# A change to a kernel

A Trainium2 kernel in Tile. Each change is traced through the code before it is run; then its result is given, and at the end why.

## The inputs

From the reference program:

~~~python
kernel_name = 'mk_conv_preact_d4_conv_nchw128_4a3cc7'
~~~

The reference program's inputs, by name, type and shape:

~~~text
x: float32 [8, 128, 64, 64]
L0_conv_conv_w: float32 [64, 64, 3, 3]
L0_conv_conv_b: float32 [64]
L0_conv_expand_w: float32 [64, 128]
L0_conv_concat_w: float32 [128, 64]
L0_conv_concat_b: float32 [64]
L0_conv_ln_g: float32 [64]
L0_conv_ln_b: float32 [64]
L0_conv_in_w: float32 [64, 256]
L0_conv_in_b: float32 [256]
L0_conv_conv1d_w: float32 [3, 128]
L0_conv_conv1d_b: float32 [128]
L0_conv_xproj_w: float32 [128, 36]
L0_conv_dt_w: float32 [4, 128]
L0_conv_dt_b: float32 [128]
L0_conv_A_log: float32 [128, 16]
L0_conv_D_ssm: float32 [128]
L0_conv_out_w: float32 [128, 64]
L0_conv_out_b: float32 [64]
L1_conv_w_down: float32 [128, 128, 9]
L1_conv_w_up: float32 [128, 128, 9]
L1_conv_w_right: float32 [128, 128, 9]
L1_conv_w_left: float32 [128, 128, 9]
L2_conv_w1: float32 [128, 128, 5, 1]
L2_conv_w3: float32 [128, 1, 3, 1]
L2_conv_w4: float32 [128, 3, 1, 8]
L3_conv_offset_w: float32 [27, 128, 3, 3]
L3_conv_offset_b: float32 [27]
L3_conv_dcn_w: float32 [128, 128, 3, 3]
L3_conv_dcn_b: float32 [128]
L3_conv_gamma: float32 [128]
L3_conv_beta: float32 [128]
~~~

## The kernel

This version passes the check below. Parts that the changes do not touch are left out, as marked.

~~~python
from contextlib import ExitStack
import numpy as np
import concourse.bass as bass
import concourse.tile as tile
from concourse import mybir
from concourse._compat import with_exitstack
from concourse.masks import make_identity
F32 = mybir.dt.float32
I32 = mybir.dt.int32
AF = mybir.ActivationFunctionType
ALU = mybir.AluOpType
PSUM = bass.MemoryType.PSUM
DRAM = bass.MemoryType.DRAM
P = 128
B, C, H, W = 8, 128, 64, 64
HW = H * W
NB2 = B // 2
GC, D, DI, N, R, KC = 64, 64, 128, 16, 4, 3
T = 512
TR = T // W
NCH = HW // T
KK = 9
SIDE = H + 3
SX = W + 4
NT = HW // P
@with_exitstack
def conv_preact_kernel(ctx: ExitStack, tc: tile.TileContext, a: dict, out: bass.AP):
    nc = tc.nc
    x_in = a["x"].rearrange("b c h w -> b c (h w)")
    y_out = out.rearrange("b c h w -> b c (h w)")
    const = ctx.enter_context(tc.tile_pool(name="const", bufs=1))
    dram = ctx.enter_context(tc.tile_pool(name="dram", bufs=1, space=DRAM))
    ident = const.tile([P, P], F32, name="ident")
    make_identity(nc, ident)
    gmat = const.tile([P, P], F32, name="gmat")
    nc.gpsimd.memset(gmat, 0.25)
    gview = gmat.rearrange("p (g q) -> p g q", q=4)
    nc.gpsimd.affine_select(
        out=gview, in_=gview, pattern=[[-4, 32], [0, 4]], compare_op=ALU.is_ge,
        fill=0.0, base=0, channel_multiplier=1,
    )
    nc.gpsimd.affine_select(
        out=gview, in_=gview, pattern=[[4, 32], [0, 4]], compare_op=ALU.is_ge,
        fill=0.0, base=3, channel_multiplier=-1,
    )
    eps = const.tile([P, 1], F32, name="eps")
    nc.gpsimd.memset(eps, 1e-5)
    x1d = [dram.tile([C, HW], F32, name=f"x1d{b}") for b in range(B)]
    x2d = [dram.tile([C, HW], F32, name=f"x2d{b}") for b in range(B)]
    od = [dram.tile([C, HW], F32, name=f"od{b}") for b in range(B)]
    x3d = [dram.tile([C, HW], F32, name=f"x3d{b}") for b in range(B)]
    tables = [dram.tile([SIDE * SX, 2 * C], F32, name=f"table{b}") for b in range(B)]
    mid = [dram.tile([P // 2, T], F32, name=f"bcd{i}") for i in range(2)], [
        [[dram.tile([DI, T], F32, name=f"{n}d{i}{h}") for n in ("dt", "u")] for h in range(2)] for i in range(2)
    ]
    norm1 = const.tile([P, B, 2], F32, name="norm1")
    A, Z = range(NB2), range(NB2, B)
    norm2 = const.tile([P, B, 2], F32, name="norm2")
    st = const.tile([P, B * NCH, 6], F32, name="bn_st")
    xp = ctx.enter_context(tc.tile_pool(name="x", bufs=1))
    w1 = ctx.enter_context(tc.tile_pool(name="l1", bufs=2))
    X = xp.tile([P, HW, NB2], F32, name="X")
    layer0(tc, a, ident, gmat, x_in, x1d, mid, norm1, Layer1First(tc, a, w1, x1d, norm1, X))
    with tc.tile_pool(name="l2w", bufs=1) as wp, tc.tile_pool(name="l2", bufs=2) as w2, tc.tile_pool(
        name="l3", bufs=2
    ) as w3, tc.tile_pool(name="l12ps", bufs=1, space=PSUM) as p2, tc.tile_pool(
        name="l3ps", bufs=2, space=PSUM
    ) as p3, tc.tile_pool(name="l3pr", bufs=1, space=PSUM) as pr, tc.manual_schedule():
        bank = p2.tile([P, T], F32, name="ps_l1")
# ... lines 70 to 73 left out
        first = add(lambda: w3.tile([P, Layer3.G3 * 4 * C], F32, tag="got", name="x_got", bufs=6), 4, A)
        for _ in range(NCH):
# ... lines 76 to 78 left out
        N = two.TICKS
# ... lines 80 to 84 left out
        def spread(thread, steps, first, last):
            ahead.append((thread, steps, first, last))
        spread(first, 3 * NCH, 0, 12)
        for i in range(NB2):
# ... lines 89 to 93 left out
        spread(add(lambda: w1.tile([P, T], F32, name="x1", bufs=3), 1, Z), NB2 * NCH, L1Z, L1R)
# ... lines 95 to 99 left out
        for n in range(min(plans), (B + 1) * N):
# ... lines 101 to 110 left out
            if l1:
                next(step)
            for f in plans.pop(n, ()):
                f()
            for k, (thread, steps, first, last) in enumerate(ahead):
                while first <= n and taken.get(k, 0) < -(-steps * min(n + 1 - first, last - first) // (last - first)):
                    taken[k] = taken.get(k, 0) + 1
                    next(thread)
        while three.late:
            three.tick()
        finish(tc, a, eps, od, x3d, y_out, st, const, kept, three.kept, X.rearrange("p n b -> p (n b)"))
def layer0(tc, a, ident, gmat, x_in, x1d, mid, norm1, layer1):
    nc = tc.nc
    bcd, dtu = mid
    CH = 2 * T
    CR = CH // W
    NCK = HW // CH
    with ExitStack() as ctx:
        wp = ctx.enter_context(tc.tile_pool(name="l0w", bufs=1))
        w2 = ctx.enter_context(tc.tile_pool(name="l0", bufs=2))
        pu = ctx.enter_context(tc.tile_pool(name="l0u", bufs=1, space=PSUM))
        pb = ctx.enter_context(tc.tile_pool(name="l0b", bufs=2, space=PSUM))
        py = ctx.enter_context(tc.tile_pool(name="l0y", bufs=1, space=PSUM))
        pl = ctx.enter_context(tc.tile_pool(name="l01", bufs=1, space=PSUM))
        pg = ctx.enter_context(tc.tile_pool(name="l0g", bufs=2, space=PSUM))
        def load(name, shape, *parts):
            t = wp.tile(shape, F32, name=name)
            for sl, src in parts:
                nc.sync.dma_start(t[sl], src)
            return t
        ALL, LO, HI = slice(0, P), slice(0, 64), slice(64, P)
        both = lambda src: ((LO, src), (HI, src))
        expand_t = load("expand_t", [P, D], (ALL, a["expand_t"]))
        concat_w = load("concat_w", [P, D], (ALL, a["concat_w"]))
# ... lines 145 to 153 left out
        c1_rows = w2.tile([P, KC * DI], F32, tag="xz", name="c1_rows", bufs=1)
# ... lines 155 to 163 left out
        with tc.manual_schedule():
            nc.scalar.preload_act_table_set("exp_and_others")
            nc.vector.tensor_add(out_b, out_b, concat_b)
            eps = wp.tile([P, 1], F32, name="eps0")
            nc.gpsimd.memset(eps, 1e-5)
            def ps_g(name):
                return pg.tile([P, T], F32, tag="g", name=name)
            avg = wp.tile([P, P], F32, name="avg")
            nc.gpsimd.memset(avg, 0.0)
            nc.gpsimd.memset(avg[LO, 0:D], 1.0 / D)
            nc.gpsimd.memset(avg[HI, D:P], 1.0 / D)
            ps = ps_g("ps_ec")
            nc.tensor.matmul(ps[LO, 0:D], lhsT=expand_t, rhs=concat_w, start=True, stop=True)
            ec = wp.tile([D, D], F32, name="ec")
            nc.vector.tensor_copy(ec, ps[LO, 0:D])
            row = wp.tile([D, 1], F32, name="row")
            nc.vector.reduce_sum(row, ec, axis=mybir.AxisListType.X)
            nc.vector.tensor_scalar_mul(row, row, -1.0 / D)
            ecc = wp.tile([D, D], F32, name="ecc")
# ... lines 183 to 185 left out
            cbc = wp.tile([P, 1], F32, name="cbc")
# ... lines 187 to 194 left out
            w_k = wp.tile([P, KC, DI], F32, name="w_k")
# ... lines 196 to 198 left out
            b_xc = wp.tile([DI, KC], F32, name="b_xc")
            nc.vector.tensor_copy(b_xc[:, 0:1], c1_w[:, 2:3])
            for i in (1, 2):
                nc.vector.tensor_add(b_xc[:, i : i + 1], b_xc[:, i - 1 : i], c1_w[:, 2 - i : 3 - i])
            nc.vector.tensor_scalar(b_xc, b_xc, in_b[:, 0:1], c1_b, ALU.mult, ALU.add)
            ps = ps_g("ps_dt")
            nc.tensor.matmul(ps[:, 0:DI], lhsT=xdt_t, rhs=dt_w, start=True, stop=True)
            w_dt = wp.tile([DI, DI], F32, name="w_dt")
# ... lines 207 to 209 left out
            m_y = wp.tile([P, 4, 32], F32, name="m_y")
            nc.gpsimd.memset(m_y, 0.0)
            nc.vector.reduce_sum(
                m_y[:, 0, 0:8], ident.rearrange("p (n d) -> p d n", d=8), axis=mybir.AxisListType.X
# ... lines 214 to 216 left out
            def norm_product(mv, gm, name):
                ps = ps_g("ps_gn")
                nc.tensor.matmul(ps[:, 0:1], lhsT=gmat, rhs=mv[:, 0:1], start=True, stop=True)
                nc.vector.tensor_copy(gm, ps[:, 0:1])
                dm = w2.tile([P, 3], F32, name=f"{name}_dm")
                nc.vector.tensor_sub(dm[:, 0:1], mv[:, 0:1], gm)
                nc.vector.scalar_tensor_tensor(
                    dm[:, 1:2], dm[:, 0:1], dm[:, 0:1], mv[:, 1:2], ALU.mult, ALU.add
                )
                ps = ps_g("ps_gv")
# ... lines 227 to 231 left out
            S = {}
            events = {}
            variances = []
            def logs(halves):
                for e, ln in halves:
                    nc.scalar.activation(ln, e, AF.Ln, bias=1.0)
                for v, _ in variances:
                    nc.scalar.activation(v, v, AF.Ln, bias=eps)
                nc.scalar.preload_act_table_set("exp_and_others")
                for v, rs in variances:
                    nc.scalar.activation(rs, v, AF.Exp, scale=-0.5)
                variances.clear()
            def at(when, what):
                events.setdefault(when, []).append(what)
            def plan_stats(b, t0):
                st = w2.tile([P, 8, 6], F32, name="st0")
                def part(i):
                    xs = w2.tile([P, T], F32, name="x_st", bufs=3)
                    nc.sync.dma_start(xs, x_in[b][:, i * T : (i + 1) * T])
                    at_next = lambda: nc.vector.bn_stats(st[:, i, :], xs)
                    return at_next
                def done():
                    mv = w2.tile([P, 2], F32, name="mv0")
                    nc.vector.bn_aggr(mv, st.rearrange("p a s -> p (a s)"))
                    gm = w2.tile([P, 1], F32, name="gm0")
                    rs = w2.tile([P, 1], F32, name="rs0")
                    variances.append((norm_product(mv, gm, "n0"), rs))
                    norm0[b] = gm, rs
                for i in range(8):
# ... lines 261 to 264 left out
            def plan_chunk(c):
# ... lines 266 to 272 left out
                def load_x():
                    s["xr"] = w2.tile([P, CR + 2, W], F32, name="xr", bufs=1)
                    nc.sync.dma_start(
                        s["xr"][:, first : first + n_rows, :], x_in[b].rearrange("p (r w) -> p r w", w=W)[:, lo:hi, :]
                    )
                def normalize():
                    gm, rs = norm0[b]
                    s["xn"] = w2.tile([P, CR + 2, W], F32, name="xn", bufs=3)
                    sl = slice(first, first + n_rows)
                    nc.vector.tensor_scalar(s["xn"][:, sl, :], s["xr"][:, sl, :], gm, rs, ALU.subtract, ALU.mult)
                def half_x(h, rows=LO):
                    return s["xn"][rows, 1 + 8 * h : 9 + 8 * h, :].rearrange("p r w -> p (r w)")
                def t_product():
                    ps = ps_g("ps_t")
                    for h, sl in enumerate((LO, HI)):
                        nc.tensor.matmul(ps[sl, :], lhsT=ecc, rhs=half_x(h), start=True, stop=True)
                    s["tc"] = w2.tile([P, T], F32, name="tcen", bufs=1)
                    s["sq"] = w2.tile([P, T], F32, name="sq", bufs=1)
                    nc.scalar.activation(s["sq"], ps, AF.Square, bias=cbc)
                    nc.scalar.activation(s["tc"], ps, AF.Identity, bias=cbc)
                def t_var():
                    ps = ps_g("ps_var")
                    nc.tensor.matmul(ps, lhsT=avg, rhs=s["sq"], start=True, stop=True)
                    nc.scalar.copy(s["sq"], ps)
                    variances.append((s["sq"], s["sq"]))
                def t_norm():
                    q = s["q"] = w2.tile([P, KC - 1 + T], F32, name="q")
                    if g == 0:
                        nc.gpsimd.memset(q[LO, 0 : KC - 1], 0.0)
                    nc.gpsimd.tensor_mul(q[:, KC - 1 :], s["tc"], s["sq"])
                def t_edge():
                    q = s["q"]
                    if g:
                        nc.scalar.copy(q[LO, 0 : KC - 1], S[c - 1]["q"][HI, T:])
                    nc.scalar.copy(q[HI, 0 : KC - 1], q[LO, T:])
                def xs_product():
                    s["xz"] = w2.tile([DI, 6, T], F32, name="xz", bufs=1)
                    pss = [ps_g("ps_x") for _ in range(2)]
                    for k in range(KC):
                        for ps, sl in zip(pss, (LO, HI)):
# ... lines 313 to 315 left out
                            )
                    for h, ps in enumerate(pss):
                        edge = KC - 1 if g == 0 and h == 0 else 0
                        x = s["xz"][:, h]
                        nc.scalar.activation(x[:, edge:], ps[:, edge:], AF.Identity, bias=b_xc[:, 2:3])
                        for i in range(edge):
                            nc.scalar.activation(
                                x[:, i : i + 1], ps[:, i : i + 1], AF.Identity, bias=b_xc[:, i : i + 1]
                            )
                def z_product():
                    pss = [ps_g("ps_z") for _ in range(2)]
                    for ps, sl in zip(pss, (LO, HI)):
                        nc.tensor.matmul(ps, lhsT=in_w[sl, DI:], rhs=s["q"][sl, KC - 1 :], start=True, stop=True)
                    for h, ps in enumerate(pss):
                        nc.scalar.activation(s["xz"][:, 2 + h], ps, AF.Identity, bias=in_b[:, 1:2])
                def silu():
                    act = w2.tile([DI, 4, T], F32, name="act")
                    nc.scalar.activation(act, s["xz"][:, 0:4], AF.Silu)
                    nc.scalar.preload_act_table_set("exp_and_others")
                    s["xc"], s["zs"] = act[:, 0:2], act[:, 2:4]
                def v_product(h):
                    if h == 0:
                        s["e"], s["rv"], s["w"] = (s["xz"][:, 2 * i : 2 * i + 2] for i in range(3))
                    ps = ps_g("ps_v")
                    nc.tensor.matmul(ps, lhsT=w_dt, rhs=s["xc"][:, h], start=True, stop=True)
                    nc.scalar.activation(s["e"][:, h], ps, AF.Abs, bias=dt_b)
                    nc.scalar.activation(s["rv"][:, h], ps, AF.Relu, bias=dt_b)
                def v_exp():
                    nc.scalar.activation(s["e"], s["e"], AF.Exp, scale=-1.0)
                def v_round():
                    nc.vector.tensor_scalar(s["w"], s["e"], 1.0, 1.0, ALU.add, ALU.subtract)
                def v_rest():
                    nc.gpsimd.tensor_sub(s["w"], s["e"], s["w"])
                def v_log():
                    logs([(s["e"], s["e"])])
                def v_sum(h):
                    w, dt = s["w"][:, h], s["rv"][:, h]
                    nc.gpsimd.tensor_add(w, w, s["e"][:, h])
                    nc.gpsimd.tensor_add(dt, w, dt)
                    nc.gpsimd.tensor_mul(w, dt, s["xc"][:, h])
                def v_store(h):
                    for k, t in enumerate((s["rv"], s["w"])):
                        nc.sync.dma_start(dtu[c % 2][h][k], t[:, h])
                def bc_product():
                    ps = ps_g("ps_bc")
                    for h in range(2):
                        nc.tensor.matmul(
                            ps[32 * h : 32 * h + 32], lhsT=xproj_w[:, R:], rhs=s["xc"][:, h], start=True, stop=True
                        )
                    bc = w2.tile([2 * 2 * N, T], F32, name="bc_n", bufs=1)
                    nc.scalar.copy(bc, ps[0 : 2 * 2 * N])
                    nc.sync.dma_start(bcd[c % 2], bc)
                def bc_spread(h):
                    b_in = s["b_in"] = w2.tile([P, T], F32, tag="tcen", name="b_in", bufs=1)
                    s["C", h] = w2.tile([P, T], F32, name="C")
                    for i, t in enumerate((b_in, s["C", h])):
                        at = 32 * h + N * i
                        nc.sync.dma_start(t, bcd[c % 2][at : at + N, :].unsqueeze(1).to_broadcast([N, 8, T]))
                def b_copy(h):
                    s["B", h] = pb.tile([P, T], F32, name="ps_b")
                    nc.scalar.copy(s["B", h], s["b_in"])
                def y_gate(h):
                    y = s["y", h] = w2.tile([DI, T], F32, name="y")
                    nc.vector.scalar_tensor_tensor(y, s["xc"][:, h], d_ssm, s["ps_y", h], ALU.mult, ALU.add)
                def y_mul(h):
                    y = s["y", h]
                    nc.gpsimd.tensor_mul(y, y, s["zs"][:, h])
                taps = [4] + [k for k in range(9) if k != 4]
                def conv_taps(ks):
                    if 4 in ks:
                        s["ps_c"] = ps_g("ps_c")
                        s["res"] = w2.tile([P, 2, T], F32, name="res", bufs=1)
                    for k in ks:
                        dy, dx = k // 3 - 1, k % 3 - 1
                        for h, sl in enumerate((HI, LO)):
                            q0 = r0 + 8 * h
                            o0, o1 = max(0, -(q0 + dy)), min(TR, H - q0 - dy)
# ... lines 393 to 399 left out
                    if taps[-1] in ks:
                        for h, sl in enumerate((HI, LO)):
                            nc.scalar.activation(
                                s["res"][HI, h], s["ps_c"][sl], AF.Relu, bias=conv_b[sl]
                            )
                def y_product():
                    ps = ps_g("ps_o")
                    for h, sl in enumerate((LO, HI)):
                        nc.tensor.matmul(ps[sl], lhsT=ec, rhs=half_x(h), start=True, stop=False)
                    for h, sl in enumerate((LO, HI)):
                        nc.tensor.matmul(ps[sl], lhsT=out_w, rhs=s["y", h], start=False, stop=True)
                    for h, sl in enumerate((LO, HI)):
                        nc.scalar.activation(s["res"][LO, h], ps[sl], AF.Relu, bias=out_b[sl])
                def out_load(h):
                    s["xo", h] = w2.tile([P, T], F32, tag="x_st", name="x_o", bufs=3)
                    at = g * CH + h * T
                    nc.sync.dma_start(s["xo", h], x_in[b][:, at : at + T])
                def out_add(h):
                    res = s["res"][:, h]
                    nc.gpsimd.tensor_add(res, res, s["xo", h])
                def out_store(h):
                    at = g * CH + h * T
                    nc.sync.dma_start(x1d[b][:, at : at + T], s["res"][:, h])
                def out_stats():
                    if g == 0:
                        s["st"] = w2.tile([P, 8, 6], F32, name="st1")
                    else:
                        s["st"] = S[c - 1]["st"]
                    for h in range(2):
                        nc.vector.bn_stats(s["st"][:, 2 * g + h, :], s["res"][:, h])
                def out_norm():
                    mv = w2.tile([P, 2], F32, name="mv1")
                    nc.vector.bn_aggr(mv, s["st"].rearrange("p a s -> p (a s)"))
                    variances.append((norm_product(mv, norm1[:, b, 0:1], "n1"), norm1[:, b, 1:2]))
                def also(f, *args):
                    return lambda: f(*args)
                at(t0 - 33, load_x)
                at(t0 - 27, normalize)
                at(t0 - 26, t_product)
                at(t0 - 25, t_var)
                if c == 0:
                    at(t0 - 39, also(logs, []))
                    at(t0 - 23, also(logs, []))
                at(t0 - 22, t_norm)
                at(t0 - 20, t_edge)
                at(t0 - 16, xs_product)
                at(t0 - 15, z_product)
                for h in range(2):
                    at(t0 - 12, also(v_product, h))
                    at(t0 - 7 + 4 * h, also(v_sum, h))
                    at(t0 - 6 + 4 * h, also(v_store, h))
                    at(t0 - 5 + 8 * h, also(bc_spread, h))
                    at(t0 - 2 + 8 * h, also(b_copy, h))
                    at(t0 + 10 + 8 * h, also(y_gate, h))
                    at(t0 + 11 + 8 * h, also(y_mul, h))
                at(t0 - 13, silu)
                at(t0 - 9, bc_product)
                at(t0 - 11, v_exp)
                at(t0 - 10, v_round)
                at(t0 - 9, v_rest)
                at(t0 - 8, v_log)
                for i, ks in enumerate((taps[0:3], taps[3:5], taps[5:7], taps[7:9])):
                    at(t0 + 12 + i, also(conv_taps, ks))
                at(t0 + 20, y_product)
                for h in range(2):
                    at(t0 + 18 + h, also(out_load, h))
                    at(t0 + 21 + h, also(out_add, h))
                    at(t0 + 22 + h, also(out_store, h))
                at(t0 + 24, out_stats)
                if g == NCK - 1:
                    at(t0 + 28, out_norm)
            def where(i):
                return i // 16, i // 8 % 2, i // 2 % 4, 2 * (i % 2)
            steps = {}
            def spread(i, k, t):
                c, h, r, j0 = where(i)
                for j in (0, 1):
                    d = 32 * (j0 + j) + 8 * r
                    src = dtu[c % 2][h][k][d : d + 8, :]
                    nc.sync.dma_start(t[:, j], src.unsqueeze(0).to_broadcast([N, 8, T]))
            def step_dt(i):
                steps[i] = {"da": w2.tile([P, 2, T], F32, name="da", bufs=5)}
                spread(i, 0, steps[i]["da"])
            def step_u(i):
                steps[i]["hb"] = w2.tile([P, 2, T], F32, name="hb", bufs=6)
                spread(i, 1, steps[i]["hb"])
            def step_decay(i):
                _, _, r, j0 = where(i)
                da = steps[i]["da"]
                for j in (0, 1):
                    nc.scalar.activation(da[:, j], da[:, j], AF.Exp, scale=a_neg[:, r, j0 + j : j0 + j + 1])
            def step_scan(i):
                c, h, r, j0 = where(i)
                s, st = S[c], steps[i]
                if r == 0 and j0 == 0:
                    s["carry", h] = w2.tile([P, 4, 4], F32, name="carry")
                hb = st["hb"]
                ub = pu.tile([P, 2, T], F32, name="ps_ub")
                nc.vector.tensor_mul(ub, hb, s["B", h].unsqueeze(1).to_broadcast([P, 2, T]))
                for j in (0, 1):
                    if h:
                        start = s["carry", 0][:, r, j0 + j : j0 + j + 1]
                    elif c % NCK:
                        start = S[c - 1]["carry", 1][:, r, j0 + j : j0 + j + 1]
                    else:
                        start = 0.0
                    nc.vector.tensor_tensor_scan(
                        hb[:, j, :], st["da"][:, j, :], ub[:, j, :], start, ALU.mult, ALU.add
                    )
            def step_carry(i):
                c, h, r, j0 = where(i)
                nc.gpsimd.tensor_copy(S[c]["carry", h][:, r, j0 : j0 + 2], steps[i]["hb"][:, :, T - 1])
            def step_weigh(i):
                c, h, r, j0 = where(i)
                hb = steps[i]["hb"]
                nc.gpsimd.tensor_mul(hb, hb, S[c]["C", h].unsqueeze(1).to_broadcast([P, 2, T]))
            def round_sum(i):
                c, h, r, _ = where(i)
                if r == 0:
                    S[c]["ps_y", h] = py.tile([DI, T], F32, name="ps_y")
                for j in range(4):
                    nc.tensor.matmul(
                        S[c]["ps_y", h][32 * j : 32 * j + 32, :],
                        lhsT=m_y[:, r, :],
                        rhs=steps[i + j // 2]["hb"][:, j % 2, :],
                        start=(r == 0), stop=(r == 3),
                    )
            n_steps = 16 * total
            layer1.begin(16 * NCK, n_steps // 2 + 38, pl.tile([P, T], F32, name="ps_l1"))
# ... lines 529 to 532 left out
            for i in range(min(events), n_steps + 60):
# ... lines 534 to 544 left out
                if 0 <= i - 1 < n_steps:
                    step_carry(i - 1)
                    step_weigh(i - 1)
                for what in events.pop(i, ()):
                    what()
                layer1.products(i)
            layer1.rest()
            logs([])
def run(thread):
    for _ in thread:
        pass
class Layer1First:
    def __init__(self, tc, a, wp, x1d, norm1, X):
        self.tc, self.a, self.wp, self.x1d, self.norm1, self.X = tc, a, wp, x1d, norm1, X
    def begin(self, batch, first, bank):
        ps = bank[:, 0 : W * NB2].rearrange("p (w b) -> p w b", b=NB2)
        self.steps = propagate(self.tc, self.a, self.wp, ps, self.X)
        self.batch, self.first = batch, first
        self.loads, self.open = {}, False
        for i in range(NB2):
            self.loads[batch * (i + 1) + 26] = load_x(self.tc, self.wp, self.x1d, self.norm1, self.X, i, i)
        next(self.steps)
    def add(self, i):
        if self.open:
            next(self.steps)
            self.open = False
    def products(self, i):
        for first, thread in self.loads.items():
            if i >= first:
                next(thread, None)
        if i >= self.first:
            self.open = next(self.steps, None) is not None
    def rest(self):
        run(self.steps)
def load_x(tc, pool, x1d, norm1, X, i, b):
    nc = tc.nc
    gm, rs = norm1[:, b, 0:1], norm1[:, b, 1:2]
    shift = pool.tile([P, 1], F32, name="shift")
    nc.vector.scalar_tensor_tensor(shift, gm, -1.0, rs, ALU.mult, ALU.mult)
    x = None
    for s in range(0, HW + T, T):
        last, x = x, None
        if s < HW:
            x = pool.tile([P, T], F32, name="x1", bufs=3)
            nc.sync.dma_start(x, x1d[b][:, s : s + T])
        if last is not None:
            nc.scalar.activation(X[:, s - T : s, i], last, AF.Identity, bias=shift, scale=rs)
        yield 1
def propagate(tc, a, wp, ps, X):
    nc = tc.nc
    K, PAD = 9, 4
    for name in ("w_down", "w_up", "w_right", "w_left"):
        w = wp.tile([P, K, P], F32, tag="w_dir", name=name, bufs=1)
# ... lines 598 to 618 left out
def group_norm(tc, pool, ps, gmat, eps, st):
    nc = tc.nc
    mv = pool.tile([P, 2], F32, name="gn_mv")
    nc.vector.bn_aggr(mv, st.rearrange("p a s -> p (a s)"))
    yield
    nc.tensor.matmul(ps[:, 0:1], lhsT=gmat, rhs=mv[:, 0:1], start=True, stop=True)
    yield
    n = pool.tile([P, 4], F32, name="gn", bufs=4)
    gm, rs, shift, dm = (n[:, i : i + 1] for i in range(4))
    nc.vector.tensor_copy(gm, ps[:, 0:1])
    nc.vector.tensor_sub(dm, mv[:, 0:1], gm)
    nc.vector.scalar_tensor_tensor(rs, dm, dm, mv[:, 1:2], ALU.mult, ALU.add)
    yield
    nc.tensor.matmul(ps[:, 1:2], lhsT=gmat, rhs=rs, start=True, stop=True)
    yield
    nc.scalar.activation(rs, ps[:, 1:2], AF.Sqrt, bias=eps)
    yield
    nc.vector.reciprocal(rs, rs)
    nc.vector.scalar_tensor_tensor(shift, gm, -1.0, rs, ALU.mult, ALU.mult)
    yield rs, shift
def residual(tc, pool, tiles, ahead, ps, gmat, eps, x1d, x2d, X, parts, norm2):
    nc = tc.nc
    todo = [(i, b, g) for i, b in parts for g in range(NCH)]
    x = {}
    for n in range(-ahead, len(todo)):
        if n + ahead < len(todo):
            i, b, g = todo[n + ahead]
            x[n + ahead] = tiles()[:, 0:T]
            nc.sync.dma_start(x[n + ahead], x1d[b][:, g * T : (g + 1) * T])
        if n < 0:
            continue
        i, b, g = todo[n]
        s = slice(g * T, (g + 1) * T)
        if g == 0:
            st = pool.tile([P, NCH, 6], F32, name="st2")
# ... lines 654 to 661 left out
class Layer2:
    TICKS = 96
    def __init__(self, tc, a, ident, gmat, eps, x2d, x3d, tables, norm2, wp, w2, pp):
        self.tc, self.ident, self.gmat, self.eps = tc, ident, gmat, eps
        self.x2d, self.x3d, self.tables, self.norm2 = x2d, x3d, tables, norm2
        self.w2, self.pp, self.wp = w2, pp, wp
        nc = self.nc = tc.nc
        self.w1 = wp.tile([P, 5, P], F32, name="w1")
        nc.sync.dma_start(self.w1, a["w1"])
        self.w3 = wp.tile([P, 3], F32, name="w3")
        nc.sync.dma_start(self.w3, a["w3"])
        self.w4s = wp.tile([P, 3, 8], F32, name="w4s")
        nc.sync.dma_start(self.w4s, a["w4"])
        self.offw = wp.tile([P, KK, 32], F32, name="offw")
        nc.vector.memset(self.offw, 0.0)
        nc.sync.dma_start(self.offw[:, :, 0 : 3 * KK], a["offset_w"])
        self.offb = wp.tile([P, 1], F32, name="offb")
# ... lines 679 to 682 left out
        self.w4 = wp.tile([P, 3, P], F32, name="w4")
# ... lines 684 to 688 left out
        base_i = w2.tile([P, NT, 3, 3, 2], I32, tag="fi", name="base_i", bufs=1)
        for half in range(2):
            sl = slice(half * 64, half * 64 + 64)
            nc.gpsimd.iota(
                base_i[sl, :, :, :, 0], pattern=[[2, NT], [1, 3], [0, 3]],
                base=half - 1, channel_multiplier=0,
            )
            nc.gpsimd.iota(
                base_i[sl, :, :, :, 1], pattern=[[0, NT], [0, 3], [1, 3]],
                base=-1, channel_multiplier=1,
            )
        self.base = wp.tile([P, NT, 2 * KK], F32, name="base")
        nc.vector.tensor_copy(self.base, base_i.rearrange("p t i j c -> p t (i j c)"))
    def plan(self, b):
        nc, w2, pp = self.nc, self.w2, self.pp
        events = {}
        def at(when, f, *args):
            events.setdefault(when, []).append(lambda: f(*args))
        rows = lambda ap: ap.rearrange("p (r w) -> p r w", w=W)
        x2_rows, x3_rows = rows(self.x2d[b]), rows(self.x3d[b])
        S = {}
        def clear():
            zero = w2.tile([SIDE, 4 * C], F32, tag="x3h", name="zero", bufs=1)
            nc.vector.memset(zero, 0.0)
            tab = self.tables[b].rearrange("(y x) c -> y x c", x=SX)
            for x0 in (0, 2 + W):
                nc.sync.dma_start(tab[:, x0 : x0 + 2, :], zero.rearrange("p (x c) -> p x c", x=2))
            for y, c0, c1 in ((0, 0, 2 * C), (1, 0, C), (2 + H, 0, 2 * C)):
                nc.sync.dma_start(tab[y, 2 : 2 + W, c0:c1], zero[0:W, c0:c1])
        def x2_load(g):
            lo, hi = max(0, g * TR - 1), min(H, g * TR + TR + 3)
            S["x2", g] = w2.tile([P, TR + 4, W], F32, name="x2")
            at_ = lo - (g * TR - 1)
            nc.sync.dma_start(S["x2", g][:, at_ : at_ + hi - lo, :], x2_rows[:, lo:hi, :])
            S["in", g] = lo, hi, at_
        def x2_norm(g):
            rs, shift = (self.norm2[:, b, i : i + 1] for i in range(2))
            lo, hi, at_ = S["in", g]
            S["xn", g] = w2.tile([P, TR + 4, W], F32, name="xn2")
            sl = slice(at_, at_ + hi - lo)
            nc.scalar.activation(S["xn", g][:, sl, :], S["x2", g][:, sl, :], AF.Identity, bias=shift, scale=rs)
        def t1_rows(g, top):
            return (0, 1) if top else (g * TR + 1, min(H, g * TR + TR + 1))
        def t1_product(g, top=False):
            a0, a1 = t1_rows(g, top)
            ps = S["ps_t1"] = pp.tile([P, TR, W], F32, tag="l2a", name="ps_t1")
# ... lines 735 to 746 left out
        def t1_copy(g, top=False):
            a0, a1 = t1_rows(g, top)
            if ("t1", g) not in S:
                t1 = S["t1", g] = w2.tile([P, TR + 2, W], F32, name="t1")
                if g == 0:
                    nc.vector.memset(t1[:, 0, :], 0.0)
                else:
                    nc.scalar.copy(t1[:, 0:2, :], S["t1", g - 1][:, TR : TR + 2, :])
                if g == NCH - 1:
                    nc.vector.memset(t1[:, TR + 1, :], 0.0)
            r = 1 - g * TR
            nc.scalar.copy(S["t1", g][:, a0 + r : a1 + r, :], S["ps_t1"][:, 0 : a1 - a0, :])
        def t4_product(g):
            ps = S["t4", g] = pp.tile([P, TR, W], F32, tag="l2b", name="ps_t4")
            for k in (1, 0, 2):
                dx = 2 * (k - 1)
                c0, c1 = max(0, -dx), min(W, W - dx)
                nc.tensor.matmul(
                    ps[:, :, c0:c1],
                    lhsT=self.w4[:, k, :],
                    rhs=S["xn", g][:, 1 : 1 + TR, c0 + dx : c1 + dx],
                    start=(k == 1),
                    stop=(k == 2),
                )
        def t3_start(g):
            acc = S["acc", g] = pp.tile([P, TR, W], F32, tag="l2a", name="ps_t3")
            nc.scalar.activation(acc, S["t1", g][:, 0:TR, :], AF.Identity, scale=self.w3[:, 0:1])
        def t3_gate(g):
            acc, t1, t4 = S["acc", g], S["t1", g], S["t4", g]
            nc.vector.scalar_tensor_tensor(acc, t1[:, 1 : 1 + TR, :], self.w3[:, 1:2], acc, ALU.mult, ALU.add)
            t3 = w2.tile([P, TR, W], F32, name="t3")
            nc.vector.scalar_tensor_tensor(t3, t1[:, 2 : 2 + TR, :], self.w3[:, 2:3], acc, ALU.mult, ALU.add)
            nc.vector.tensor_mul(t4, t3, t4)
            nc.vector.tensor_add(t3, S["x2", g][:, 1 : 1 + TR, :], t4)
            S["x3", g] = t3.rearrange("p r w -> p (r w)")
            nc.sync.dma_start(self.x3d[b][:, g * T : (g + 1) * T], S["x3", g])
        def x3_stats(g):
            if g == 0:
                S["st"] = w2.tile([P, NCH, 6], F32, name="st3")
            nc.vector.bn_stats(S["st"][:, g, :], S["x3", g])
        def x3_norm_stats(n):
            if n == 0:
                ps = pp.tile([P, T], F32, tag="l2a", name="gn_ps")
                S["norm"] = group_norm(self.tc, w2, ps, self.gmat, self.eps, S["st"])
            S["n3"] = next(S["norm"])
        HR = H // 2
        def x3_load(u):
            r0 = u * HR
            lo, hi = max(0, r0 - 1), min(H, r0 + HR + 1)
            S["x3h"] = w2.tile([P, HR + 2, W], F32, name="x3h", bufs=1)
            S["at"] = slice(lo - (r0 - 1), hi - (r0 - 1))
            if u:
                nc.vector.memset(S["x3h"][:, HR + 1, :], 0.0)
            nc.sync.dma_start(S["x3h"][:, S["at"], :], x3_rows[:, lo:hi, :])
        def x3_norm():
            rs, shift = S["n3"]
            v = S["x3h"][:, S["at"], :]
            nc.scalar.activation(v, v, AF.Identity, bias=shift, scale=rs)
        def tokens(t0):
            bank = "l2b" if t0 % 4 else "l2a"
            ps = S["tok", t0] = pp.tile([P, 2, 2, P], F32, tag=bank, name="ps_tok")
            for j in range(2):
                for dy in range(2):
                    r = 1 + 2 * ((t0 + j) % (NT // 2)) + dy
                    nc.tensor.transpose(
                        ps[:, j, dy, :], S["x3h"][:, r : r + 2, :].rearrange("p r w -> p (r w)"), self.ident
                    )
        def tokens_out(t0):
            if t0 % 4 == 0:
                S["tok"] = w2.tile([P, 4, 2, C], F32, name="tok")
            tok, j0 = S["tok"], t0 % 4
            nc.scalar.copy(tok[:, j0 : j0 + 2], S.pop(("tok", t0)))
            if j0 == 0:
                return
# ... lines 821 to 830 left out
        def offsets(ks, u):
            if 4 in ks:
                S["off"] = pp.tile([P, TR, W], F32, tag="l2b", name="ps_off")
# ... lines 834 to 847 left out
        def offsets_copy():
            omc = S["omc"] = w2.tile([P, T], F32, tag="t3", name="omc")
            nc.scalar.activation(omc, S["off"].rearrange("p r w -> p (r w)"), AF.Identity, bias=self.offb)
        def offsets_turn():
            ps = S["ps_om"] = pp.tile([P, 4, 4, 32], F32, tag="l2a", name="ps_om")
            for m in range(4):
                nc.tensor.transpose(
                    ps[:, m].rearrange("p j o -> p (j o)"), S["omc"][:, m * P : (m + 1) * P], self.ident
                )
        def offsets_out(u):
            ps = S["ps_om"]
            if u == 0:
                S["om"] = w2.tile([P, NT, 3 * KK], F32, name="om", bufs=1)
            om = S["om"][:, u * 16 : u * 16 + 16, :].rearrange("p (j m) o -> p m j o", m=4)
            for m in range(4):
                nc.scalar.copy(om[:, m], ps[:, m, :, 0 : 3 * KK])
        def yx(ap):
            v = ap.rearrange("p t (k c) -> p t k c", c=2)
            return v[:, :, :, 0], v[:, :, :, 1]
        def tile18(name, tag=None):
            return w2.tile([P, NT, 2 * KK], F32, tag=tag or name, name=name, bufs=1)
        def positions():
            pos = S["pos"] = tile18("pos")
            nc.vector.tensor_add(pos, S["om"][:, :, 0 : 2 * KK], self.base)
            nc.vector.tensor_scalar(pos, pos, -2.0, float(H), ALU.max, ALU.min)
            S["mask"] = w2.tile([P, NT, KK], F32, name="mask", bufs=1)
            nc.scalar.activation(S["mask"], S["om"][:, :, 2 * KK :], AF.Sigmoid)
        def floors():
            fi = w2.tile([P, NT, 2 * KK], I32, name="fi", bufs=1)
            nc.vector.tensor_copy(fi, S["pos"])
            fl = S["fl"] = tile18("fl")
            nc.vector.tensor_copy(fl, fi)
            up = S["up"] = tile18("up", "fi")
            nc.vector.tensor_tensor(up, fl, S["pos"], ALU.is_gt)
            nc.vector.tensor_sub(fl, fl, up)
        def fractions():
            nc.vector.tensor_sub(S["pos"], S["pos"], S["fl"])
            nc.vector.tensor_scalar(S["up"], S["pos"], -1.0, 1.0, ALU.mult, ALU.add)
            S["wgt"] = w2.tile([P, NT, KK, 4], F32, name="wgt")
            S["idx"] = w2.tile([P, NT, KK], I32, name="idx")
            fy, fx = yx(S["fl"])
            lin = S["lin"] = w2.tile([P, NT, KK], F32, name="lin", bufs=1)
            nc.vector.scalar_tensor_tensor(lin, fy, float(SX), fx, ALU.mult, ALU.add)
            nc.vector.tensor_scalar_add(S["idx"], lin, float(2 * SX + 2))
        def weights(dy):
            lo, hi = S["up"], S["pos"]
            nc.vector.tensor_mul(S["lin"], S["mask"], yx((lo, hi)[dy])[0])
            for dx, w in enumerate((lo, hi)):
                nc.vector.tensor_mul(S["wgt"][:, :, :, 2 * dx + dy], S["lin"], yx(w)[1])
            if dy:
                self.done[b] = S["idx"], S["wgt"]
# ... lines 899 to 915 left out
        for u in range(2):
# ... lines 917 to 919 left out
            at(t, x3_norm)
            for i, ks in enumerate(((4, 0, 1), (2, 3, 5), (6, 7, 8))):
                at(t + 1 + i, offsets, ks, u)
            at(t + 4, offsets_copy)
# ... lines 924 to 934 left out
    def keep(self, batches, kept):
        room = [(tag, n) for tag, n in (("x2", 1), ("xn2", 1), ("t1", 1), ("t3", 1), ("tok", 2)) for _ in range(2)]
        todo = [(b, g) for b in range(B - batches, B) for g in range(NCH)]
        for tag, n in room + [("x3h", 4)]:
            t = self.w2.tile([P, n * T], F32, tag=tag, name="x3k", bufs=1 if tag == "x3h" else 2)
            for i in range(n):
                b, g = todo.pop(0)
                kept[b, g] = t[:, i * T : (i + 1) * T]
                self.nc.sync.dma_start(kept[b, g], self.x3d[b][:, g * T : (g + 1) * T])
                yield
class Layer3:
    PAIR, G3, WT = 2, 3, 4
    KEEP = 2
    def __init__(self, tc, a, ident, tables, od, st, wp, w2, pp, pr_pool, more):
        nc = self.nc = tc.nc
        self.ident, self.tables, self.od, self.st = ident, tables, od, st
        self.w2, self.pp, self.more = w2, pp, more
        self.dcn_w = wp.tile([P, KK, P], F32, name="dcn_w")
        nc.sync.dma_start(self.dcn_w, a["dcn_w"])
        self.dcn_b = wp.tile([P, 1], F32, name="dcn_b")
        nc.sync.dma_start(self.dcn_b, a["dcn_b"])
        self.prod = pr_pool.tile([P, 2, T], F32, name="prod")
        self.samp, self.blocks, self.kept = {}, {}, {}
        self.late = {}
        self.n = 0
    def later(self, ticks, f, *args):
        self.late.setdefault(self.n + ticks, []).append(lambda: f(*args))
    def block_weights(self, done, n):
        b, t = n // (NT // self.WT), n % (NT // self.WT) * self.WT
        if n in self.blocks or b not in done:
            return
        w = self.prod[:, n % 2, self.G3 * C : self.G3 * C + self.WT * KK * 2]
        w = self.blocks[n] = w.rearrange("p (t k q) -> p t k q", k=KK, q=2)
        self.nc.scalar.copy(w, done[b][1][:, t : t + self.WT, :, 0:2])
    def gather(self, b, t, k0, done, halves, more):
# ... lines 970 to 976 left out
        if not more:
            got = self.w2.tile([P, G3, 4, C], F32, name="got", bufs=6)
# ... lines 979 to 982 left out
        for k in range(G3):
            nc.gpsimd.indirect_dma_start(
                out=got[:, k, :, :].rearrange("p q c -> p (q c)"),
                out_offset=None,
# ... lines 987 to 989 left out
        for k in range(G3):
            for q in (2, 3):
                nc.scalar.activation(
                    got[:, k, q, :], got[:, k, q, :], AF.Identity, scale=wgt[:, t, k0 + k, q : q + 1]
                )
        prod = self.prod[:, :, 0 : G3 * C].rearrange("p q (k c) -> p k q c", c=C)
# ... lines 996 to 1001 left out
    def sides(self, halves, got, prod):
        nc = self.nc
        if halves == 2:
            nc.vector.tensor_add(got[:, :, 0:2, :], prod, got[:, :, 2:4, :])
        else:
            nc.vector.tensor_add(prod[:, :, 0, :], prod[:, :, 0, :], got[:, :, 2, :])
            nc.vector.tensor_add(got[:, :, 1, :], prod[:, :, 1, :], got[:, :, 3, :])
            nc.vector.tensor_add(got[:, :, 0, :], prod[:, :, 0, :], got[:, :, 1, :])
    def turn(self, halves, got, t, k0):
        nc = self.nc
        ps = self.pp.tile([P, self.G3, P], F32, name="ps_s")
        for k in range(self.G3):
            if halves == 1:
                nc.tensor.transpose(ps[:, k, :], got[:, k, 0, :], self.ident)
                continue
            for q in range(2):
                nc.tensor.matmul(ps[:, k, :], lhsT=got[:, k, q, :], rhs=self.ident, start=(q == 0), stop=(q == 1))
        self.later(1, self.keep, ps, t, k0)
    def keep(self, ps, t, k0):
        if t % self.PAIR == 0:
            self.samp[k0] = self.w2.tile([P, self.G3, self.PAIR * P], F32, name="samp", bufs=4)
        col = t % self.PAIR * P
        self.nc.scalar.copy(self.samp[k0][:, :, col : col + P], ps)
    def convolve(self, b, t0, k0):
        nc, N2, samp = self.nc, self.PAIR * P, self.samp[k0]
        if k0 == 0:
            self.ps_o = self.pp.tile([P, N2], F32, name="ps_o", bufs=1)
        ps = self.ps_o
        for k in range(k0, k0 + self.G3):
            nc.tensor.matmul(
                ps, lhsT=self.dcn_w[:, k, :], rhs=samp[:, k - k0, :], start=(k == 0), stop=(k == KK - 1)
            )
        if k0 + self.G3 == KK:
            self.later(1, self.biased, b, t0, ps)
    def biased(self, b, t0, ps):
        nc, N2 = self.nc, self.PAIR * P
        n = (b - B + self.KEEP) * NCH + t0 // 4
        if t0 % 4 == 0 and n < 0:
            self.out = self.w2.tile([P, T], F32, name="o_out")
        elif t0 % 4 == 0:
            if n % 3 == 0:
                self.place = self.w2.tile([P, self.G3 * 4 * C], F32, tag="got", name="o_kept", bufs=6)
            self.out = self.kept[b, t0 // 4] = self.place[:, n % 3 * T : (n % 3 + 1) * T]
        o = self.out[:, t0 % 4 * P : t0 % 4 * P + N2]
        nc.scalar.activation(o, ps, AF.Identity, bias=self.dcn_b)
        if t0 % 4:
            self.later(2, self.store, b, t0 // 4, self.out)
    def store(self, b, g, out):
        if (b, g) not in self.kept:
            self.nc.sync.dma_start(self.od[b][:, g * T : (g + 1) * T], out)
        self.nc.vector.bn_stats(self.st[:, b * NCH + g, :], out)
    def tick(self, b=None, i=0, done=None, halves=2, more=False):
        for f in self.late.pop(self.n, ()):
            f()
        if b is not None:
            self.gather(b, i // 3, i % 3 * self.G3, done, halves, more)
        self.n += 1
def finish(tc, a, eps, od, x3d, y_out, st, wp, x3k, odk, room):
    nc = tc.nc
    E, AHEAD = 2 * T, 8
    gamma = wp.tile([P, 1], F32, name="gamma")
    nc.sync.dma_start(gamma, a["gamma"])
    beta = wp.tile([P, 1], F32, name="beta")
    nc.sync.dma_start(beta, a["beta"])
    todo = [(b, g) for b in range(B) if (b, 0) not in odk for g in range(HW // E)]
    def place(n):
        at = n % AHEAD * 2 * E
        return room[:, at : at + E], room[:, at + E : at + 2 * E]
    def loads(n):
        if n < len(todo):
            b, g = todo[n]
            for t, d in zip(place(n), (x3d, od)):
                nc.sync.dma_start(t, d[b][:, g * E : (g + 1) * E])
    for n in range(AHEAD):
        loads(n)
    mv = wp.tile([P, 2], F32, name="bn_mv")
    nc.vector.bn_aggr(mv, st.rearrange("p a s -> p (a s)"))
    sc = wp.tile([P, 1], F32, name="bn_sc")
    nc.scalar.activation(sc, mv[:, 1:2], AF.Sqrt, bias=eps)
    nc.vector.reciprocal(sc, sc)
    nc.vector.tensor_mul(sc, sc, gamma)
    parts = [(x3k[b, g], odk[b, g], y_out[b][:, g * T : (g + 1) * T]) for b, g in odk]
    parts += [(*place(n), y_out[b][:, g * E : (g + 1) * E]) for n, (b, g) in enumerate(todo)]
    for n in range(len(parts) + 1):
        if n < len(parts):
            _, v, _ = parts[n]
            nc.vector.tensor_scalar(v, v, mv[:, 0:1], sc, ALU.subtract, ALU.mult)
            nc.scalar.activation(v, v, AF.Identity, bias=beta)
        if n:
            x3, v, out = parts[n - 1]
            nc.vector.scalar_tensor_tensor(v, v, 0.1, v, ALU.mult, ALU.max)
            nc.gpsimd.tensor_add(x3, x3, v)
            nc.scalar.dma_start(out, x3)
            if n > len(odk):
                loads(n - 1 - len(odk) + AHEAD)
def layouts(i):
    col = lambda v: v.reshape(-1, 1)
    return {
        "x": i["x"],
        "conv_w": i["L0_conv_conv_w"].transpose(1, 2, 3, 0).reshape(GC, 9, GC),
        "conv_b": col(i["L0_conv_conv_b"]),
        "expand_t": i["L0_conv_expand_w"].transpose(1, 0),
        "concat_w": i["L0_conv_concat_w"],
        "concat_b": col(i["L0_conv_concat_b"]),
        "ln_g": col(i["L0_conv_ln_g"]),
        "ln_b": col(i["L0_conv_ln_b"]),
        "in_w": i["L0_conv_in_w"],
        "in_b": i["L0_conv_in_b"].reshape(2, DI).transpose(1, 0),
        "conv1d_rows": i["L0_conv_conv1d_w"].reshape(1, -1),
        "conv1d_w": i["L0_conv_conv1d_w"].transpose(1, 0),
        "conv1d_b": col(i["L0_conv_conv1d_b"]),
        "xproj_w": i["L0_conv_xproj_w"],
        "xdt_t": i["L0_conv_xproj_w"][:, 0:R].transpose(1, 0),
        "dt_w": i["L0_conv_dt_w"],
        "dt_b": col(i["L0_conv_dt_b"]),
        "A_log": i["L0_conv_A_log"].reshape(4, 4, 8, N).transpose(3, 2, 1, 0).reshape(P, 4, 4),
        "D_ssm": col(i["L0_conv_D_ssm"]),
        "out_w": i["L0_conv_out_w"],
        "out_b": col(i["L0_conv_out_b"]),
        "w_down": i["L1_conv_w_down"].transpose(1, 2, 0),
        "w_up": i["L1_conv_w_up"].transpose(1, 2, 0),
        "w_right": i["L1_conv_w_right"].transpose(1, 2, 0),
        "w_left": i["L1_conv_w_left"].transpose(1, 2, 0),
        "w1": i["L2_conv_w1"].reshape(C, C, 5).transpose(1, 2, 0),
        "w3": i["L2_conv_w3"].reshape(C, 3),
        "w4": i["L2_conv_w4"].reshape(C, 3, 8),
        "offset_w": i["L3_conv_offset_w"].reshape(3 * KK, C, KK).transpose(1, 2, 0),
        "offset_b": col(i["L3_conv_offset_b"]),
        "dcn_w": i["L3_conv_dcn_w"].reshape(C, C, KK).transpose(1, 2, 0),
        "dcn_b": col(i["L3_conv_dcn_b"]),
        "gamma": col(i["L3_conv_gamma"]),
        "beta": col(i["L3_conv_beta"]),
    }
def kernel(**inputs):
    import concourse.bacc as _bacc
    from concourse.bass_utils import run_bass_kernel_spmd as _run
    nc = _bacc.Bacc("TRN2", target_bir_lowering=False, num_devices=1)
    arrays, args = {}, {}
    for name, v in layouts({k: np.asarray(v) for k, v in inputs.items()}).items():
        v = np.ascontiguousarray(v)
        arrays[f"in_{name}"] = v
        args[name] = nc.dram_tensor(f"in_{name}", v.shape, mybir.dt.from_np(v.dtype), kind="ExternalInput").ap()
    out = nc.dram_tensor("out", (B, C, H, W), F32, kind="ExternalOutput").ap()
    with tile.TileContext(nc) as tc:
# ... lines 1146 to 1148 left out
~~~

## The check

Each version is built for the chip and then run in the instruction-level simulator with its race detector on. The run must end, and the outputs must be finite and agree with the reference within bounds. A version can fail by a data race, a semaphore race, a deadlock, NaN or inf, wrong values, a read of memory that it has not written, or a refusal by the build. The simulator fills memory that was never written with NaN and refuses most reads of bytes that still belong to an earlier tile. Tile gives a tile its slot at its first write; tiles of one tag take their slots in the order in which the code first writes them, while other ready work may be reordered; a deadlock over slots is found when the kernel is built.

## Change 1, to the kernel above

~~~diff
--- before.py
+++ after.py
@@ -475,7 +475,7 @@
                 c, h, r, j0 = where(i)
                 for j in (0, 1):
                     d = 32 * (j0 + j) + 8 * r
-                    src = dtu[c % 2][h][k][d : d + 8, :]
+                    src = S[c][("rv", "w")[k]][d : d + 8, h]
                     nc.sync.dma_start(t[:, j], src.unsqueeze(0).to_broadcast([N, 8, T]))
             def step_dt(i):
                 steps[i] = {"da": w2.tile([P, 2, T], F32, name="da", bufs=5)}
@@ -1080,20 +1080,29 @@
     nc.scalar.activation(sc, mv[:, 1:2], AF.Sqrt, bias=eps)
     nc.vector.reciprocal(sc, sc)
     nc.vector.tensor_mul(sc, sc, gamma)
-    parts = [(x3k[b, g], odk[b, g], y_out[b][:, g * T : (g + 1) * T]) for b, g in odk]
-    parts += [(*place(n), y_out[b][:, g * E : (g + 1) * E]) for n, (b, g) in enumerate(todo)]
+    shift = wp.tile([P, 1], F32, name="bn_shift")
+    nc.vector.scalar_tensor_tensor(shift, mv[:, 0:1], sc, beta, ALU.mult, ALU.subtract)
+    nc.vector.tensor_scalar_mul(shift, shift, -1.0)
+    here = [(x3k[b, g], odk[b, g], y_out[b][:, g * T : (g + 1) * T]) for b, g in odk]
+    parts = []
+    for n, (b, g) in enumerate(todo):
+        parts.append((*place(n), y_out[b][:, g * E : (g + 1) * E]))
+        if n % 3 == 2:
+            parts += [here.pop(0) for _ in range(2) if here]
+    parts += here
+    m = AHEAD
     for n in range(len(parts) + 1):
         if n < len(parts):
             _, v, _ = parts[n]
-            nc.vector.tensor_scalar(v, v, mv[:, 0:1], sc, ALU.subtract, ALU.mult)
-            nc.scalar.activation(v, v, AF.Identity, bias=beta)
+            nc.scalar.activation(v, v, AF.Identity, bias=shift, scale=sc)
         if n:
             x3, v, out = parts[n - 1]
             nc.vector.scalar_tensor_tensor(v, v, 0.1, v, ALU.mult, ALU.max)
-            nc.gpsimd.tensor_add(x3, x3, v)
+            nc.vector.tensor_add(x3, x3, v)
             nc.scalar.dma_start(out, x3)
-            if n > len(odk):
-                loads(n - 1 - len(odk) + AHEAD)
+            if x3.shape[-1] == E:
+                loads(m)
+                m += 1
 def layouts(i):
     col = lambda v: v.reshape(-1, 1)
     return {
~~~

### Trace

1. The diff, hunk by hunk.
   - `spread` in `layer0`: the DMA source changes from the DRAM tile `dtu[c % 2][h][k]` to the SBUF views `S[c]["rv"]` and `S[c]["w"]`, partitions `d : d + 8`, half `h`. Both are slices of the tile `xz` (pool `w2`, `bufs=1`). The destinations `da` (`bufs=5`) and `hb` (`bufs=6`) are unchanged.
   - `finish`, scalars: a new `shift` [P, 1] tile `bn_shift` in `const`, made by two vector instructions.
   - `finish`, order: `parts` now interleaves kept blocks of width T with loaded blocks of width E.
   - `finish`, loop: subtract-multiply plus bias becomes one activation, the add moves from gpsimd to vector, and `loads(m)` replaces the index formula.

2. Names and shapes in `spread`. `("rv", "w")[k]` gives `rv` for k = 0 and `w` for k = 1. `v_store` pairs them in the same order: `enumerate((s["rv"], s["w"]))`.
   `v_product(0)` sets `s["e"], s["rv"], s["w"]` to `s["xz"][:, 2 * i : 2 * i + 2]`, so `rv` is columns 2:4 of `xz` and `w` is columns 4:6. The slice `[d : d + 8, h]` is [8, T]. For i = 0, d is 0 and 32; for i = 15, r = 3 and j0 = 2, so d is 88 and 120. The rows stay within 128.
   The bytes are final after `v_sum(h)`, at t0 - 7 + 4h, where gpsimd writes `dt` and `w`. Reads under these names after that point carry the intended values, as far as tile identity goes.

3. Form of the source. `src.unsqueeze(0).to_broadcast([N, 8, T])` puts a dimension of step 0 and count 16 in front. The partition step becomes dimension 1.
   In DRAM that is an ordinary address pattern. In SBUF, the Trainium skill's page "DMA: Bandwidth & Descriptors" states that the DGE takes the partition from dim 0 only, and that a non-leading dimension stepping whole partitions builds and runs but mis-addresses. On the chip the eight rows would therefore not be partitions d to d+7. Whether the simulator reproduces this is not stated, so it stands as a possible wrong-value or stray-read fault. By that page the form alone does not stop the build.

4. How long must `xz` live now? Before the change, the last readers of chunk c's `rv` and `w` were the `v_store` calls at t0 - 6 and t0 - 2, after `v_sum` at t0 - 7 and t0 - 3. The next chunk's `xs_product` is at its own t0 - 16. `where(i)` gives `i // 16` as the chunk, and `n_steps = 16 * total`, so chunk c owns steps 16c to 16c + 15.
   The line setting t0 for a chunk is among the lines left out. Consistent values are t0 = 16c: `y_gate(0)` at t0 + 10 follows the eight steps of half 0, and `y_gate(1)` at t0 + 18 follows steps 8 to 15.
   Then `xs_product` of chunk c + 1 is at 16(c + 1) - 16 = 16c. The old lifetime ended at 16c - 2 and the single slot was free just in time.

5. When are the new reads issued? The loop lines that call `step_dt` and `step_u` are left out, but the pools bound their lead. `step_dt(i)` takes a `da` tile of 5 and `step_u(i)` an `hb` tile of 6. Step i's `hb` is held until `round_sum`, after its scan.
   - Step 15 of chunk 0 needs the sixteenth `da` tile. It reuses the slot of step 10, whose last reader is the scan of step 10.
   - Thus the read of `S[0]["rv"]` for step 15 can complete only after the scan of step 10, at about tick 10 or later. `xs_product` of chunk 1 is in the events of tick 0.
   - Middle chunk c = 5: `xs_product` of chunk 6 is at tick 80, while step 95 is loaded only after about tick 90.
   - The last chunk has no successor, so it has no conflict. Every earlier chunk has one.

6. Does a line separate the two uses? `s["xz"] = w2.tile([DI, 6, T], F32, name="xz", bufs=1)` makes a new tile of the same tag. Its first write is the scalar activation into `x[:, edge:]` in `xs_product`. That write needs the slot, and a tile's release depends on all its accessors, which now include the sixteen steps' `spread` DMAs. No copy of `rv` or `w` to another buffer stands between, since `spread` no longer reads `dtu`.

7. Following the wait. Chunk 1's `xz` write on the scalar queue at tick 0 waits for the release of chunk 0's `xz`. That release waits for the load of step 15 into `da`, which waits for the scan of step 10. This scan waits for `step_decay(10)`, a scalar `AF.Exp` on `da`.
   The block is under `tc.manual_schedule()`, so the code's order stands. The decay of step 10 comes after tick 0's `xs_product` activation: its `da` tile is itself at most five steps ahead of the scans. The scalar engine is strict FIFO, so the decay sits behind the write waiting for it, and the cycle closes.
   Could a larger lead in the hidden loop avoid it? Sixteen steps in flight would need sixteen `da` tiles. With five, the loads would themselves wait for later scans, which again need decays. No lead clears it.

8. `finish`, scalars. `shift` = mean · sc - beta, then times -1, gives beta - mean · sc. The activation computes `sc * v + shift` = (v - mean) · sc + beta, which matches the former pair up to rounding. `beta` is loaded by DMA before it is read. `sc` and `shift` are [P, 1] SBUF operands, legal for the activation's scale and bias.

9. `finish`, order and slots. `KEEP = 2` keeps batches 6 and 7, so `here` has 16 entries and `todo` has 6 · 4 = 24. `n % 3 == 2` holds at n = 2, 5, ..., 23, eight times, popping two each: all 16 leave and `parts += here` adds none. The total is 40.
   The k-th wide block frees slot k % 8, and `loads(m)` then has m = 8 + k, the same slot. For k = 0, m = 8 uses slot 0; for k = 15, m = 23 uses slot 7; from k = 16, `n < len(todo)` stops the load. Kept parts have width 512, so `x3.shape[-1] == E` skips them. The refill is written after `nc.scalar.dma_start(out, x3)`, and Tile tracks that reader.
   The vector add has two SBUF inputs, both starting at partition 0, so they share a quadrant. This hunk closes clean.

10. Weighing. The `finish` changes hold. The SBUF broadcast of step 3 is, by that page, a real addressing fault on the chip. The slot cycle of steps 5 to 7 comes earlier, when the slots are assigned, and recurs at every chunk boundary. The forecast is a deadlock over the single `xz` slot, found at build. The main rival is wrong values or a stray read from the partition dimension placed behind the broadcast.

Verdict before the run: it deadlocks (chance of passing: 5 in 100).

### Result

The version deadlocked.

~~~text
DeadlockException: Deadlock detected!
Tile ps_z_461 (needed by I-463, InstMatmult from kernel.py::328) is waiting for a slot of tag 'g' of pool 'l0g' (bufs=2); all of that tag's slots are held by ps_x_435, ps_x_436.
Tile xz_434 (needed by I-443, InstActivation from kernel.py::320) is waiting for a slot of tag 'xz' (without tag= or offset=, a tile's tag is its name) of pool 'l0' (bufs=1); all of that tag's slots are held by xz_319.
Tile hb_495 (needed by I-496, InstDMACopy from kernel.py::479) is waiting for a slot of tag 'hb' (without tag= or offset=, a tile's tag is its name) of pool 'l0' (bufs=6); all of that tag's slots are held by hb_393, hb_402, hb_414, hb_429, hb_454, hb_474.
If the tiles on a line above must be live at the same time, raise bufs= for their tag or give some of them another tag.
  line 1154, in kernel: with tile.TileContext(nc) as tc:
~~~

## Trying a fix

Steps 4 to 7 found this: `xz_434`, needed by I-443, waits for the one slot held by `xz_319`; `hb_495` and `ps_z_461` wait in the same knot. One repair is to end the reads of `xz` at `v_store`. Returning the source to `dtu` does so, and cures step 3's partition form.

~~~diff
--- before.py
+++ after.py
@@ -476,5 +476,5 @@
                 for j in (0, 1):
                     d = 32 * (j0 + j) + 8 * r
-                    src = S[c][("rv", "w")[k]][d : d + 8, h]
+                    src = dtu[c % 2][h][k][d : d + 8, :]
                     nc.sync.dma_start(t[:, j], src.unsqueeze(0).to_broadcast([N, 8, T]))
             def step_dt(i):
~~~

The last readers of `rv` and `w` are again the `v_store` calls, ahead of the next chunk's `xs_product`, so the single `xz` slot comes free as in the passing kernel. No large tile is added. What remains new is `finish`: one [P, 1] tile, a folded bias, a vector add and interleaved blocks whose refill slots match by step 9's count. A fault there that the deadlock hid is the residual risk, and a small one. Chance of passing: 94 in 100.

The patched version passed the check.

The run confirms that the deadlock is gone and that the `finish` hunk passes the check along with it; its parts were not tested one by one, and the patched version was not run on a chip. The patch cures the fault and gives up one part of the change, the direct SBUF source in `spread`. That `v_store` comes ahead of the next `xs_product` in ticks rests on the left-out line that sets t0.

## Why change 1 failed

The deciding rule is that a tile's slot is held until all its accesses, reads and writes, are done; as the check states, a deadlock over slots is found at build. Before the change, `src = dtu[c % 2][h][k][d : d + 8, :]` read the DRAM copies that `v_store` had written. The late, step-paced loads were therefore no readers of the `bufs=1` tile, and the stores alone ended the life of `rv` and `w`.

On a chip. The build stops while the instructions are being ordered, so no program exists and nothing reaches a chip.

The trace in hindsight. The forecast was right, and steps 5 to 7 decided it. The trace closed the cycle through `da` and the decay on the scalar queue; the message lists waits for `hb` and `g` slots and none for a `da` slot. The activations that would write `xz_434` must also read the `ps_x` tiles that hold both `g` slots, so `ps_z_461` waits behind them. The link back to `hb` is likely the tensor queue, where the `round_sum` matmuls that would free an `hb` slot stand behind the `ps_z` matmul; their order rests on left-out loop lines. The ticks in steps 4, 5 and 7 rested on t0 = 16c and on left-out loop lines; the result confirms the overlap, not those ticks. Step 3's mis-addressing of an SBUF source whose partition step is not in dim 0 was never run; the patched version reads DRAM in `spread` and does not have it. Step 9's count for `finish` agrees with the passing run.

To carry over. When a DMA round trip through DRAM is replaced by direct reads of an SBUF tile, compare the last new reader with the first write of the tile that next takes its slot, and follow what the late readers themselves wait for.
